# A change to a kernel

A Trainium2 kernel in raw Bass. Each change is traced through the code before it is run; then its result is given, and at the end why.

## The inputs

From the reference program:

~~~python
kernel_name = 'mk_conv_seq_d1_conv_nchw32_8a6eb4'
~~~

The reference program's inputs, by name, type and shape:

~~~text
x: float32 [8, 32, 512, 512]
L0_conv_w_yl: float32 [32, 32, 42, 42]
L0_conv_w_yh: float32 [32, 32, 3, 42, 42]
~~~

## The kernel

This version passes the check below. Lines that stand in the diff are not repeated here, as marked.

~~~python
from contextlib import ExitStack
import numpy as np
import concourse.bass as bass
from concourse import mybir
from concourse.alu_op_type import AluOpType as ALU
F32 = mybir.dt.float32
P = 128
BATCH, CHANNELS, SIZE = 8, 32, 512
IMAGES = BATCH * CHANNELS
ROW_RUN = SIZE // P
SEGS = SIZE // P
BANDS, COEFS = 2, 42
ROWS = BANDS * COEFS
NEAR, STEP3, TILE = 25, 16, 32
SLOTS = 8
TURNS = IMAGES // SLOTS
TURNS_BATCH = CHANNELS // SLOTS
GROUP = 4
# ... lines 19 to 31 stand in the diff
               -0.031582039318031156, 0.0005538422009938016, 0.004777257511010651, -0.00107730108499558])
TAPS = len(LO)
HI = LO[::-1] * np.where(np.arange(TAPS) % 2, -1.0, 1.0)
LEVELS = 4
def analysis(n, taps):
    out = (n + TAPS - 1) // 2
    pad = (2 * (out - 1) - n + TAPS) // 2
    m = np.zeros((out, n))
    for r in range(out):
        for k in range(TAPS):
            c = 2 * r + k - pad
            c = -1 - c if c < 0 else c
            c = 2 * n - 1 - c if c >= n else c
            m[r, c] += taps[k]
    return m
def synthesis(n, taps):
    m = np.zeros((2 * n + 2 - TAPS, n))
    for s in range(m.shape[0]):
        for r in range(n):
            k = s + TAPS - 2 - 2 * r
            if 0 <= k < TAPS:
                m[s, r] = taps[k]
    return m
def low(levels):
    a, s, sizes = np.eye(SIZE), np.eye(SIZE), [SIZE]
    for _ in range(levels):
        a = analysis(sizes[-1], LO) @ a
        s = s @ synthesis(a.shape[0], LO)[:sizes[-1]]
        sizes.append(a.shape[0])
    return a, s, sizes[-1]
A3H, A4, A3W = 0, 128, 464
SW, SH, EYE, NEG = 592, 1104, 1616, 1744
CONSTS = NEG + 32
def constants():
    a, s, n = low(LEVELS - 1)
    last = np.concatenate([analysis(n, t) for t in (LO, HI)])
    back = np.concatenate([s @ synthesis(COEFS, t)[:n] for t in (LO, HI)], axis=1)
    c = np.zeros((P, CONSTS))
    for g in range(SEGS):
        part = slice(TILE * g, TILE * g + TILE)
        near = slice(STEP3 * g, STEP3 * g + NEAR)
        for r in range(ROW_RUN):
            at = A3H + TILE * r
            c[part, at:at + NEAR] = a[near, P * g + r:P * g + P:ROW_RUN].T
        for m in range(GROUP):
            turned = TILE * ((g + m) % SEGS)
            c[turned:turned + NEAR, A4 + ROWS * m:A4 + ROWS * (m + 1)] = last[:, near].T
        at = A3W + TILE * g
        c[:, at:at + NEAR] = a[near, P * g:P * g + P].T
    c[:ROWS, SW:SW + SIZE] = back.T
    for r in range(ROW_RUN):
        c[:ROWS, SH + P * r:SH + P * r + P] = back[r::ROW_RUN].T
# ... lines 84 to 92 stand in the diff
        def sb(name, shape):
            return ctx.enter_context(nc.sbuf_tensor(name, shape, F32))
        def sem(name):
            return ctx.enter_context(nc.semaphore(name))
        def sems(name, n):
# ... lines 98 to 128 stand in the diff
        x_loaded = sems("x_loaded", SLOTS)
        h_done = sems("h_done", HALVES)
        h_begun = sem("h_begun")
        h_copied = sem("h_copied")
        t_done = sem("t_done")
        t_copied = sem("t_copied")
        w_done = sem("w_done")
        w_copied = sem("w_copied")
        c_done = sem("c_done")
# ... lines 138 to 149 stand in the diff
        picked = sems("picked", 2)
        s_done = sems("s_done", 2)
        s_copied = sems("s_copied", 2)
        o_done = sems("o_done", 2)
        added = sems("added", 2)
        x_stored = sems("x_stored", SLOTS)
        early_loaded = sems("early_loaded", EARLY)
        early_stored = sem("early_stored")
# ... lines 158 to 166 stand in the diff
            for c in range(SLOTS):
                sp.dma_start(x_sb[:, c], x_rows[c]).then_inc(x_loaded[c], 16)
            with sp.Fori(1, TURNS) as t:
                for c in range(SLOTS):
# ... lines 171 to 206 stand in the diff
            def refill(c, t, first):
                sp.wait_ge(x_stored[c], 16 * (t - (c < EARLY)))
                sp.dma_start(x_sb[:, c], x_rows[first + c]).then_inc(x_loaded[c], 16)
            def after_first(c):
                if 2 <= c < 2 + EARLY:
                    refill(c - 2, 2, IMAGES - 3 * SLOTS)
                elif c >= 2:
                    refill(c - 2, 1, IMAGES - 2 * SLOTS)
            def after_second(c):
                if c < 2:
                    refill(c + SLOTS - 2, 1, IMAGES - 2 * SLOTS)
                elif c >= 2 + EARLY:
                    refill(c - 2, 2, IMAGES - 3 * SLOTS)
            for c in range(0, SLOTS, 2):
                store(c, 0, IMAGES - SLOTS)
                store(c + 1, 0, IMAGES - SLOTS)
                after_first(c)
                after_first(c + 1)
            for c in range(0, SLOTS, 2):
                for d in (c, c + 1):
                    if d < EARLY:
                        sp.wait_ge(added[1], SLOTS + d + 2)
                        sp.dma_start(out_rows[IMAGES - 2 * SLOTS + d], early[d]).then_inc(early_stored, 16)
                    else:
                        store(d, 1, IMAGES - 2 * SLOTS)
                after_second(c)
                after_second(c + 1)
            with sp.Fori(2, TURNS - 1) as t:
                first = t * -SLOTS + (IMAGES - SLOTS)
                after = t * -SLOTS + (IMAGES - 2 * SLOTS)
                for c in range(0, SLOTS, 2):
                    store(c, t, first)
                    store(c + 1, t, first)
                    for d in (c, c + 1):
                        if d < 2:
                            refill(d + SLOTS - 2, t, first)
                        else:
                            refill(d - 2, t + 1, after)
            for c in range(0, SLOTS, 2):
                store(c, TURNS - 1, 0)
                store(c + 1, TURNS - 1, 0)
                for d in (c, c + 1):
                    if d < 2:
                        refill(d + SLOTS - 2, TURNS - 1, 0)
            sp.wait_ge(early_stored, 16 * EARLY)
            for c in range(SLOTS):
                sp.wait_ge(x_stored[c], 16 * (TURNS - (c < EARLY)))
# ... lines 254 to 261 stand in the diff
                for m in range(GROUP):
                    pe.wait_ge(x_loaded[GROUP * a + m], 16 * (t + 1))
                pe.wait_ge(h_copied, GROUP * n)
                pe.sem_inc(h_begun, 1)
                for r in range(ROW_RUN):
                    for g in range(SEGS):
                        part = slice(TILE * g, TILE * g + TILE)
                        for m in range(GROUP):
                            to = TILE * ((g + m) % SEGS)
                            last = nc.tensor.matmul(ps[to:to + TILE, m], const[part, A3H + TILE * r:A3H + TILE * r + TILE],
                                                    x_sb[part, GROUP * a + m, r], start=r == 0, stop=r == ROW_RUN - 1)
                last.then_inc(h_done[a], 1)
            def turn_stage(a, t, m):
                n = GROUP * (HALVES * t + a) + m
                pe.wait_ge(h_copied, n + 1)
                if m >= 2:
                    pe.wait_ge(t_copied, n - 1)
                else:
                    pe.wait_ge(t_copied, GROUP * (HALVES * t + a))
                for k in range(SEGS):
                    last = nc.tensor.matmul(ps[:, 4 + m % 2, ROWS * k:ROWS * k + ROWS], along_h[:, m, P * k:P * k + P],
                                            const[:, A4 + ROWS * m:A4 + ROWS * (m + 1)], start=True, stop=True)
                last.then_inc(t_done, 1)
            def w_stage(n, after=None):
                pe.wait_ge(t_copied, GROUP * n + GROUP)
                if after is not None:
                    pe.wait_ge(m_copied, STEPS * after + STEPS)
                for k in range(SEGS):
                    at = A3W + TILE * k
                    last = nc.tensor.matmul(ps[TILE * k:TILE * k + TILE, 6, 0:GROUP * ROWS], const[:, at:at + TILE],
                                            turned[:, k].rearrange("p m r -> p (m r)"), start=True, stop=True)
                last.then_inc(w_done, 1)
            def last_stage(n):
                pe.wait_ge(w_copied, n + 1)
                pe.wait_ge(c_copied, n)
                nc.tensor.matmul(ps[0:ROWS, 7, 0:GROUP * ROWS], const[:, A4:A4 + ROWS], third,
                                 start=True, stop=True).then_inc(c_done, 1)
            def channels_stage(v, b):
                if v == 0:
                    pe.wait_ge(c_copied, CHANNELS // GROUP * (b + 1))
# ... lines 302 to 308 stand in the diff
                last.then_inc(m_done, 1)
            def turn1(t, first=False, batch=None):
                for a in range(HALVES):
                    n = HALVES * t + a
                    h_stage(a, t)
                    before = not first or a > 0
                    if before:
                        w_stage(n - 1, after=batch if a else None)
                    turn_stage(a, t, 0)
                    if before:
                        last_stage(n - 1)
                    for m in range(1, GROUP):
                        turn_stage(a, t, m)
                        if batch is not None and a == 0:
                            channels_stage(2 * m - 2, batch)
                            channels_stage(2 * m - 1, batch)
            turn1(0, first=True)
            with pe.Fori(1, TURNS_BATCH) as t:
                turn1(t)
            with pe.Fori(1, BATCH) as b:
                turn1(TURNS_BATCH * b, batch=b - 1)
                with pe.Fori(1, TURNS_BATCH) as r:
                    turn1(TURNS_BATCH * b + r)
            w_stage(HALVES * TURNS - 1)
# ... lines 333 to 367 stand in the diff
                                            start=True, stop=True, is_transpose=True)
                last.then_inc(d_done, 1)
            def spread_stage(c, t):
                p, n = c % 2, SLOTS // 2 * t + c // 2
                pe.wait_ge(picked[p], n + 1)
                pe.wait_ge(s_copied[p], n + 1)
                nc.tensor.matmul(ps[0:ROWS, p], pick[:, p], const[:, SW:SW + SIZE],
                                 start=True, stop=True).then_inc(s_done[p], 1)
            def out_stage(c, t):
                p, n = c % 2, SLOTS * t + c
                pe.wait_ge(s_copied[p], SLOTS // 2 * t + c // 2 + 2)
                for half in range(2):
                    pe.wait_ge(added[half], n + 1)
                    for k in (2 * half, 2 * half + 1):
                        last = nc.tensor.matmul(ps[:, 2 + k], const[:, SH + P * k:SH + P * k + P], spread[:, p],
                                                start=True, stop=True)
                    last.then_inc(o_done[half], 1)
            def turn2(t, last=False, batch=None):
                for c in range(SLOTS):
                    if c < SLOTS - 1:
                        spread_stage(c + 1, t)
                    elif not last:
                        spread_stage(0, t + 1)
                    out_stage(c, t)
# ... lines 392 to 400 stand in the diff
                    turn2(TURNS_BATCH * k + r)
                turn2(TURNS_BATCH * k + TURNS_BATCH - 1, batch=k + 1)
            with pe.Fori(TURNS - TURNS_BATCH, TURNS - 1) as t:
                turn2(t)
            turn2(TURNS - 1, last=True)
# ... lines 406 to 414 stand in the diff
            def copy_c(n):
                i = (GROUP * n) & (CHANNELS - GROUP)
                act.wait_ge(c_done, n + 1)
                nc.scalar.copy(coef[0:ROWS, :, bass.ds(i, GROUP)],
                               ps[0:ROWS, 7, 0:GROUP * ROWS].rearrange("p (m r) -> p r m", m=GROUP),
                               ).then_inc(c_copied, 1)
# ... lines 421 to 427 stand in the diff
                for a in range(HALVES):
                    for m in range(GROUP):
                        copy_h(a, t, m)
                    if not first or a > 0:
                        copy_c(HALVES * t + a - 1)
                    if batch is not None and a == 0:
                        for v in range(STEPS):
                            copy_m(v, batch)
            turn1(0, first=True)
            with act.Fori(1, TURNS_BATCH) as t:
                turn1(t)
            with act.Fori(1, BATCH) as b:
                turn1(TURNS_BATCH * b, batch=b - 1)
                with act.Fori(1, TURNS_BATCH) as r:
                    turn1(TURNS_BATCH * b + r)
# ... lines 443 to 490 stand in the diff
                p, n = c % 2, SLOTS // 2 * t + c // 2
                act.wait_ge(s_done[p], n + 1)
                act.wait_ge(o_done[1], SLOTS * t + c)
                nc.scalar.copy(spread[0:ROWS, p], ps[0:ROWS, p]).then_inc(s_copied[p], 1)
            def turn2(t, last=False, batch=None):
                for c in range(SLOTS):
                    if batch is not None and 2 <= c <= 4:
                        copy_delta(2 * (c - 2), batch)
                        copy_delta(2 * (c - 2) + 1, batch)
                    if c < SLOTS - 2:
# ... lines 501 to 507 stand in the diff
                    elif not last:
                        copy_spread(0, t + 1)
# ... lines 510 to 518 stand in the diff
            with act.Fori(0, BATCH - 1) as k:
                with act.Fori(0, TURNS_BATCH - 1) as r:
                    turn2(TURNS_BATCH * k + r)
                turn2(TURNS_BATCH * k + TURNS_BATCH - 1, batch=k + 1)
            with act.Fori(TURNS - TURNS_BATCH, TURNS - 1) as t:
                turn2(t)
            turn2(TURNS - 1, last=True)
        @block.vector
        def _(dve):
            for a in range(2):
                dve.sem_inc(added[a], 1)
            nc.vector.memset(diag[:], 0.0).then_inc(diag_cleared, 1)
            def copy_turned(a, t, m):
                dve.wait_ge(t_done, GROUP * (HALVES * t + a) + m + 1)
                nc.vector.tensor_copy(turned[:, :, m], ps[:, 4 + m % 2, 0:SEGS * ROWS].rearrange("p (k r) -> p k r", k=SEGS),
                                      ).then_inc(t_copied, 1)
            def copy_w(n):
                dve.wait_ge(w_done, n + 1)
                nc.vector.tensor_copy(third, ps[:, 6, 0:GROUP * ROWS]).then_inc(w_copied, 1)
            def turn1(t, first=False):
                for a in range(HALVES):
                    if not first or a > 0:
                        copy_w(HALVES * t + a - 1)
                    for m in range(GROUP):
                        copy_turned(a, t, m)
            turn1(0, first=True)
# ... lines 545 to 571 stand in the diff
                    part = rows[:, 2 * half:2 * half + 2]
                    nc.vector.tensor_tensor(part, ps[:, 2 + 2 * half:4 + 2 * half], part,
                                            ALU.add).then_inc(added[half], 1)
            for c in range(SLOTS):
                add(c, 0, x_sb[:, c])
            for c in range(SLOTS):
                if c < EARLY:
                    dve.wait_ge(early_loaded[c], 16)
                    add(c, 1, early[c])
                else:
                    dve.wait_ge(x_loaded[c], 16 * (TURNS + 1))
                    add(c, 1, x_sb[:, c])
            with dve.Fori(2, TURNS) as t:
                for c in range(SLOTS):
                    dve.wait_ge(x_loaded[c], 16 * (TURNS + t - (c < EARLY)))
                    add(c, t, x_sb[:, c])
def kernel(x, L0_conv_w_yl, L0_conv_w_yh):
    import concourse.bacc as bacc
    from concourse.bass_utils import run_bass_kernel_spmd
    w = np.concatenate([np.asarray(L0_conv_w_yl)[:, :, None], np.asarray(L0_conv_w_yh)], axis=2)
    w = w.reshape(CHANNELS, CHANNELS, BANDS, BANDS, COEFS, COEFS)
    w = w.transpose(0, 1, 3, 4, 2, 5).reshape(CHANNELS, CHANNELS, LINES, Q, PARTS, U)
# ... lines 594 to 601 stand in the diff
    out = nc.dram_tensor("out", (BATCH, CHANNELS, SIZE, SIZE), F32, kind="ExternalOutput").ap()
    wavelet_mix_kernel(nc, *args, out)
    r = run_bass_kernel_spmd(nc, [arrays], core_ids=[0])
    return r.results[0]["out"]
~~~

## The check

Each version is built for the chip and then run in the instruction-level simulator with its race detector on. The run must end, and the outputs must be finite and agree with the reference within bounds. A version can fail by a data race, a semaphore race, a deadlock, NaN or inf, wrong values, a read of memory that it has not written, or a refusal by the build. The simulator fills memory that was never written with NaN and refuses most reads of bytes that still belong to an earlier tile.

## Change 1, to the kernel above

~~~diff
--- before.py
+++ after.py
@@ -19,13 +19,15 @@
 HALVES = SLOTS // GROUP
 Q = 4
 LINES = ROWS // Q
-STEPS = -(-LINES // 4)
 FULL = LINES // 4
+STEPS = FULL + 1
 U = 14
 PARTS = ROWS // U
-WBUFS = 3
+GROUP3 = PARTS // 2
 QB = Q * BATCH
 W_CHUNK = U * 4 * CHANNELS
+REST = (U, U // 2)
+REST_BANK = 4
 EARLY = 6
 LO = np.array([0.11154074335008017, 0.4946238903983854, 0.7511339080215775, 0.3152503517092432,
                -0.22626469396516913, -0.12976686756709563, 0.09750160558707936, 0.02752286553001629,
@@ -84,9 +86,11 @@
     c[:, EYE:EYE + P] = np.eye(P)
     c[:, NEG:NEG + 32] = -np.tile(np.eye(32), (4, 1))
     return c.astype(np.float32)
-def lines(v):
-    return 4 if v < FULL else LINES - 4 * FULL
-def wavelet_mix_kernel(nc, x, w_full, w_rest, consts, out):
+def lines(s):
+    return 4 if s else 1
+def first_row(s):
+    return 4 * Q * (s - 1) if s else 4 * Q * FULL
+def wavelet_mix_kernel(nc, x, w_full, w_left_in, consts, out):
     x_rows = x.rearrange("b i (p r) w -> (b i) p r w", r=ROW_RUN)
     out_rows = out.rearrange("b i (p r) w -> (b i) p r w", r=ROW_RUN)
     with ExitStack() as ctx:
@@ -98,31 +102,51 @@
             return [sem(f"{name}{i}") for i in range(n)]
         const = sb("const", [P, CONSTS])
         x_sb = sb("x_sb", [P, SLOTS, ROW_RUN, SIZE])
-        mix_sb = sb("mix_sb", [P, STEPS, BATCH, 4, ROWS])
+        mix_sb = sb("mix_sb", [P, STEPS, 4, ROWS, BATCH])
         pick = sb("pick", [P, 2, ROWS])
-        spread = sb("spread", [P, 2, SIZE])
+        now = sb("now", [P, 4, GROUP3 * U, BATCH])
+        assert 4 * GROUP3 * U * BATCH >= 2 * SIZE
+        first_stage = const[:, 0:Q * ROWS]
+        assert Q * ROWS <= SW
+        spread = now[:].rearrange("p l u b -> p (l u b)")[:, 0:2 * SIZE].rearrange("p (a w) -> p a w", a=2)
         IMAGE = ROW_RUN * SIZE
-        work = sb("work", [P, EARLY * IMAGE])
-        along_h = work[:, 0:GROUP * SIZE].rearrange("p (m w) -> p m w", m=GROUP)
-        at = GROUP * SIZE
+        RING = 2 * IMAGE + CHANNELS * ROWS
+        DIAG = RING + PARTS * W_CHUNK
+        WORK = DIAG + 2 * 4 * U * QB
+        work = sb("work", [P, WORK])
+        along_h = work[:, 0:IMAGE].rearrange("p (m w) -> p m w", m=GROUP)
+        at = IMAGE
         turned = work[:, at:at + SEGS * GROUP * ROWS].rearrange("p (k m r) -> p k m r", k=SEGS, m=GROUP)
         at += SEGS * GROUP * ROWS
         third = work[:, at:at + GROUP * ROWS]
-        at += GROUP * ROWS
-        coef = work[:, at:at + CHANNELS * ROWS].rearrange("p (r i) -> p r i", i=CHANNELS)
-        used = at + CHANNELS * ROWS
-        free = (EARLY * IMAGE - used) // IMAGE
-        early = work[:, :].rearrange("p (a r w) -> p a r w", a=EARLY, r=ROW_RUN)
-        early = [early[:, (e - free) % EARLY] for e in range(EARLY)]
-        both = sb("both", [P, WBUFS * W_CHUNK + 2 * 4 * U * QB])
-        w_sb = both[:, 0:WBUFS * W_CHUNK].rearrange("p (a n) -> p a n", a=WBUFS)
-        at = WBUFS * W_CHUNK
-        diag = both[:, at:at + 2 * 4 * U * QB].rearrange(
-            "p (a l u n) -> p a l u n", a=2, l=4, u=U)
-        delta = both[:, 0:2 * CHANNELS * ROWS].rearrange("p (a r) -> p a r", r=ROWS)
-        assert 2 * CHANNELS * ROWS <= at
-        stage = both[:, at:at + STEPS * Q * ROWS].rearrange("p (v r) -> p v r", v=STEPS)
+        assert at + GROUP * ROWS <= 2 * IMAGE
+        coef = work[:, 2 * IMAGE:RING].rearrange("p (r i) -> p r i", i=CHANNELS)
+        w_sb = work[:, RING:DIAG].rearrange("p (a n) -> p a n", a=PARTS)
+        w_left = work[:, RING + 4 * W_CHUNK:RING + 4 * W_CHUNK + ROWS * CHANNELS].rearrange(
+            "p (r o) -> p r o", o=CHANNELS)
+        assert ROWS * CHANNELS <= 2 * W_CHUNK
+        diag = work[:, DIAG:WORK].rearrange("p (a l u n) -> p a l u n", a=2, l=4, u=U)
+        early = [0, IMAGE] + [RING + IMAGE * e for e in range(EARLY - 2)]
+        early = [work[:, e:e + IMAGE].rearrange("p (r w) -> p r w", r=ROW_RUN) for e in early]
+        APART = -(-(RING + IMAGE * (EARLY - 2) - 2 * IMAGE) // ROWS)
+        at = 2 * IMAGE + (APART + CHANNELS) * ROWS
+        delta = work[:, 2 * IMAGE:at].rearrange("p (a r) -> p a r", r=ROWS)
+        assert at + STEPS * Q * ROWS <= WORK
+        stage = work[:, at:at + STEPS * Q * ROWS].rearrange("p (v r) -> p v r", v=STEPS)
         ps = ctx.enter_context(nc.psum_tensor("ps", [P, 8, 512], F32))
+        def diag_of(j):
+            return diag[:, j % 2, :, 0:REST[j] if j < 2 else U]
+        def lines_of(j):
+            if j < 2:
+                at = 4 * REST[0] * j
+                return mix_sb[:, 0, 0, at:at + 4 * REST[j]].rearrange("p (l u) b -> p l u b", l=4)
+            v, c = divmod(j - 2, PARTS)
+            return mix_sb[:, v + 1, :, U * c:U * c + U]
+        def left_of(j, l):
+            u = REST[j]
+            at = 4 * REST[0] * j + u * l
+            of = ps[32 * l:32 * l + 32, REST_BANK + j, 0:u * QB].rearrange("p (u q b) -> p q u b", q=Q, b=BATCH)
+            return mix_sb[0:CHANNELS, 0, :, at:at + u], of
         const_loaded = sem("const_loaded")
         cleared = sem("cleared")
         diag_cleared = sem("diag_cleared")
@@ -138,12 +162,17 @@
         c_copied = sem("c_copied")
         m_done = sem("m_done")
         m_copied = sem("m_copied")
-        w_loaded = sems("w_loaded", WBUFS)
+        left_loaded = sem("left_loaded")
+        w_loaded = sems("w_loaded", PARTS)
+        neg_begun = sem("neg_begun")
+        now_copied = sem("now_copied")
+        first_staged = sem("first_staged")
+        neg_done = sem("neg_done")
         low_built = sems("low_built", 2)
         high_built = sems("high_built", 2)
         mixed = sems("mixed", 2)
-        mixed_copied = sems("mixed_copied", 2)
-        first_staged = sem("first_staged")
+        mixed_copied = sem("mixed_copied")
+        left_copied = sem("left_copied")
         staged = sem("staged")
         d_done = sem("d_done")
         d_copied = sem("d_copied")
@@ -158,9 +187,8 @@
         block = ctx.enter_context(nc.Block())
         @block.gpsimd
         def _(pool):
-            nc.gpsimd.memset(mix_sb[:, FULL], 0.0).then_inc(cleared, 1)
+            nc.gpsimd.memset(mix_sb[:, 0], 0.0).then_inc(cleared, 1)
             nc.gpsimd.memset(pick[:], 0.0).then_inc(cleared, 1)
-            nc.gpsimd.memset(spread[:], 0.0).then_inc(cleared, 1)
         @block.sync
         def _(sp):
             sp.dma_start(const[:], consts).then_inc(const_loaded, 16)
@@ -171,36 +199,28 @@
                     if c % GROUP == 0:
                         sp.wait_ge(h_done[c // GROUP], t)
                     sp.dma_start(x_sb[:, c], x_rows[SLOTS * t + c]).then_inc(x_loaded[c], 16)
-            def load_w(c, v, weights):
-                sp.dma_start(w_sb[:, c % WBUFS, 0:weights.shape[-1]], weights).then_inc(w_loaded[c % WBUFS], 16)
-            def weights_used(c, v):
-                sp.wait_ge(mixed[c % 2], PARTS // 2 * v + c // 2 + 2)
+            def load_w(p):
+                sp.dma_start(w_sb[:, p % PARTS], w_full[p]).then_inc(w_loaded[p % PARTS], 16)
+            def pieces_mixed(j):
+                sp.wait_ge(mixed[j % 2], j // 2 + 1)
             def load_early(e):
                 sp.dma_start(early[e], x_rows[IMAGES - 2 * SLOTS + e]).then_inc(early_loaded[e], 16)
-            for c in range(WBUFS):
-                load_w(c, 0, w_full[c])
-            for e in range(free):
+            sp.dma_start(w_left, w_left_in).then_inc(left_loaded, 16)
+            for p in range(4):
+                load_w(p)
+            sp.wait_ge(t_done, TURNS * SLOTS)
+            load_early(0)
+            sp.wait_ge(c_done, TURNS * HALVES)
+            load_early(1)
+            for p in range(4, PARTS * FULL):
+                if p < PARTS:
+                    pieces_mixed(1)
+                else:
+                    pieces_mixed(p - PARTS + 2)
+                load_w(p)
+            for e in range(2, EARLY):
+                pieces_mixed(PARTS * (FULL - 1) + e - 1 + 2)
                 load_early(e)
-            for c in range(WBUFS, PARTS):
-                weights_used(c - WBUFS, 0)
-                load_w(c, 0, w_full[c])
-                sp.wait_ge(m_done, STEPS * BATCH)
-                load_early(free + c - WBUFS)
-            with sp.Fori(1, FULL) as v:
-                for c in range(PARTS):
-                    if c < WBUFS:
-                        weights_used(c + PARTS - WBUFS, v - 1)
-                    else:
-                        weights_used(c - WBUFS, v)
-                    load_w(c, v, w_full[PARTS * v + c])
-            for e in range(free + WBUFS, EARLY):
-                load_early(e)
-            for c in range(PARTS):
-                if c < WBUFS:
-                    weights_used(c + PARTS - WBUFS, FULL - 1)
-                else:
-                    weights_used(c - WBUFS, FULL)
-                load_w(c, FULL, w_rest[c])
             def store(c, t, first):
                 sp.wait_ge(added[1], SLOTS * t + c + 2)
                 sp.dma_start(out_rows[first + c], x_sb[:, c]).then_inc(x_stored[c], 16)
@@ -254,8 +274,8 @@
         @block.tensor
         def _(pe):
             for a in range(2):
-                pe.sem_inc(mixed[a], 1)
                 pe.sem_inc(o_done[a], 1)
+            pe.sem_inc(d_copied, 1)
             pe.wait_ge(const_loaded, 16)
             def h_stage(a, t):
                 n = HALVES * t + a
@@ -302,7 +322,7 @@
                 if v >= 2:
                     pe.wait_ge(m_copied, STEPS * b + v - 1)
                 for n in range(lines(v)):
-                    h = Q * (4 * v + n)
+                    h = first_row(v) + Q * n
                     last = nc.tensor.matmul(ps[:, 6 + v % 2, P * n:P * n + ROWS],
                                             coef[0:ROWS, h:h + Q].rearrange("p q i -> p (q i)"),
                                             const[0:ROWS, EYE:EYE + ROWS], start=True, stop=True, is_transpose=True)
@@ -333,35 +353,91 @@
             last_stage(HALVES * TURNS - 1)
             for v in range(STEPS):
                 channels_stage(v, BATCH - 1)
-            def mix(c, v, n):
-                a, wb = c % 2, c % WBUFS
-                w = w_sb[:, wb, 0:U * n * CHANNELS].rearrange("p (u l o) -> p u l o", u=U, l=n)
-                pe.wait_ge(low_built[a], PARTS // 2 * v + c // 2 + 1)
-                pe.wait_ge(high_built[a], PARTS // 2 * v + c // 2 + 1)
-                pe.wait_ge(mixed_copied[a], PARTS // 2 * v + c // 2 + 1)
-                for l in range(n):
-                    nc.tensor.matmul(ps[32 * l:32 * l + 32, a, 0:U * QB], const[:, NEG:NEG + CHANNELS],
-                                     diag[:, a, l].rearrange("p u n -> p (u n)"), start=True, stop=False)
-                pe.wait_ge(w_loaded[wb], 16 * (PARTS // WBUFS * v + c // WBUFS + 1))
-                for u in range(U):
-                    for l in range(n):
-                        last = nc.tensor.matmul(ps[32 * l:32 * l + 32, a, QB * u:QB * u + QB],
+            def take_away(g, i, n):
+                if i == 0:
+                    pe.wait_ge(now_copied, (n + 4) // 4 if type(n) is int else n)
+                else:
+                    pe.wait_ge(neg_done, n)
+                pe.sem_inc(neg_begun, 1)
+                for j in range(GROUP3):
+                    c, q = GROUP3 * g + j, (i + j) % Q
+                    part = slice(32 * q, 32 * q + 32)
+                    for l in range(4):
+                        to = ps[32 * l:32 * l + 32, c, 0:U * QB].rearrange("p (u q b) -> p q u b", q=Q, b=BATCH)
+                        last = nc.tensor.matmul(to[:, q], const[part, NEG:NEG + CHANNELS],
+                                                now[part, l, U * j:U * j + U], start=i == 0, stop=False)
+                last.then_inc(neg_done, 1)
+            def mix_left(j):
+                u_all = REST[j]
+                pe.wait_ge(low_built[j], 1)
+                pe.wait_ge(high_built[j], 1)
+                for l in range(4):
+                    nc.tensor.matmul(ps[32 * l:32 * l + 32, REST_BANK + j, 0:u_all * QB], const[:, NEG:NEG + CHANNELS],
+                                     diag_of(j)[:, l].rearrange("p u n -> p (u n)"), start=True, stop=False)
+                pe.wait_ge(left_loaded, 16)
+                for u in range(u_all):
+                    for l in range(4):
+                        last = nc.tensor.matmul(ps[32 * l:32 * l + 32, REST_BANK + j, QB * u:QB * u + QB],
+                                                w_left[:, 4 * REST[0] * j + u_all * l + u], diag[:, j, l, u],
+                                                start=False, stop=u == u_all - 1)
+                last.then_inc(mixed[j], 1)
+            def mix(c, v, columns):
+                a = c % 2
+                w = w_sb[:, c].rearrange("p (u l o) -> p u l o", u=U, l=4)
+                if columns.start == 0:
+                    pe.wait_ge(low_built[a], PARTS // 2 * v + c // 2 + 2)
+                    pe.wait_ge(high_built[a], PARTS // 2 * v + c // 2 + 2)
+                    pe.wait_ge(w_loaded[c], 16 * v + 16)
+                for u in columns:
+                    for l in range(4):
+                        last = nc.tensor.matmul(ps[32 * l:32 * l + 32, c, QB * u:QB * u + QB],
                                                 w[:, u, l], diag[:, a, l, u], start=False, stop=u == U - 1)
-                last.then_inc(mixed[a], 1)
+                if columns.stop == U:
+                    last.then_inc(mixed[a], 1)
+            def first_coefs(v):
+                pe.wait_ge(first_staged, v + 1)
+                pe.wait_ge(d_copied, v + 1)
+                for q in range(Q):
+                    last = nc.tensor.matmul(ps[0:ROWS, 6, P * q:P * q + P], first_stage[:, ROWS * q:ROWS * (q + 1)],
+                                            const[:, EYE:EYE + P], start=True, stop=True, is_transpose=True)
+                last.then_inc(d_done, 1)
+            early_half, late_half = range(0, U // 2), range(U // 2, U)
+            take_away(0, 0, 0)
+            take_away(0, 1, 1)
+            mix_left(0)
+            take_away(0, 2, 2)
+            mix_left(1)
+            take_away(0, 3, 3)
             with pe.Fori(0, FULL) as v:
-                for c in range(PARTS):
-                    mix(c, v, 4)
-            for c in range(PARTS):
-                mix(c, FULL, lines(FULL))
-            for a in range(2):
-                pe.wait_ge(mixed_copied[a], STEPS * PARTS // 2 + 1)
-            def coefs_stage(v, k, first=False):
-                if first:
-                    pe.wait_ge(first_staged, v + 1)
-                else:
-                    pe.wait_ge(staged, STEPS * (k - 1) + v + 1)
-                if v >= 2:
-                    pe.wait_ge(d_copied, STEPS * k + v - 1)
+                n = 8 * v + 4
+                mix(0, v, early_half)
+                pe.wait_ge(mixed_copied, 4 + PARTS * v)
+                pe.wait_ge(left_copied, 4)
+                take_away(1, 0, 2 * v + 2)
+                mix(0, v, late_half)
+                take_away(1, 1, n + 1)
+                mix(1, v, early_half)
+                take_away(1, 2, n + 2)
+                mix(1, v, late_half)
+                take_away(1, 3, n + 3)
+                mix(2, v, early_half)
+                mix(2, v, late_half)
+                first_coefs(v)
+                mix(3, v, early_half)
+                pe.wait_ge(mixed_copied, 4 + PARTS * v + GROUP3)
+                take_away(0, 0, 2 * v + 3)
+                mix(3, v, late_half)
+                take_away(0, 1, n + 5)
+                mix(4, v, early_half)
+                take_away(0, 2, n + 6)
+                mix(4, v, late_half)
+                take_away(0, 3, n + 7)
+                mix(5, v, early_half)
+                mix(5, v, late_half)
+            first_coefs(FULL)
+            def coefs_stage(v, k):
+                pe.wait_ge(staged, STEPS * (k - 1) + v + 1)
+                pe.wait_ge(d_copied, STEPS * k + v)
                 for q in range(Q):
                     last = nc.tensor.matmul(ps[0:ROWS, 6 + v % 2, P * q:P * q + P],
                                             stage[:, v, ROWS * q:ROWS * (q + 1)], const[:, EYE:EYE + P],
@@ -392,9 +468,8 @@
                     if batch is not None and 1 <= c <= 3:
                         coefs_stage(2 * (c - 1), batch)
                         coefs_stage(2 * (c - 1) + 1, batch)
-            for v in range(STEPS):
-                coefs_stage(v, 0, first=True)
-            pe.wait_ge(cleared, 3)
+            pe.wait_ge(cleared, 2)
+            pe.wait_ge(now_copied, 2 * FULL + 1)
             spread_stage(0, 0)
             with pe.Fori(0, BATCH - 1) as k:
                 with pe.Fori(0, TURNS_BATCH - 1) as r:
@@ -406,9 +481,8 @@
         @block.scalar
         def _(act):
             for a in range(2):
-                act.sem_inc(mixed_copied[a], 1)
                 act.sem_inc(s_copied[a], 1)
-            act.wait_ge(cleared, 3)
+            act.wait_ge(cleared, 2)
             def copy_h(a, t, m):
                 act.wait_ge(h_done[a], t + 1)
                 nc.scalar.copy(along_h[:, m], ps[:, m]).then_inc(h_copied, 1)
@@ -421,7 +495,7 @@
             def copy_m(v, b):
                 n = lines(v)
                 act.wait_ge(m_done, STEPS * b + v + 1)
-                nc.scalar.copy(mix_sb[:, v, b, 0:n],
+                nc.scalar.copy(mix_sb[:, v, 0:n, :, b],
                                ps[:, 6 + v % 2, 0:P * n].rearrange("p (l r) -> p l r", l=n)[:, :, 0:ROWS],
                                ).then_inc(m_copied, 1)
             def turn1(t, first=False, batch=None):
@@ -443,48 +517,60 @@
             copy_c(HALVES * TURNS - 1)
             for v in range(STEPS):
                 copy_m(v, BATCH - 1)
-            def build_high(c, v, n):
-                a = c % 2
-                act.wait_ge(mixed[a], PARTS // 2 * v + c // 2 + 1)
-                for q in range(Q - 1, Q):
-                    part = slice(32 * q, 32 * q + 32)
-                    src = mix_sb[part, v, :, 0:n, U * c:U * c + U].rearrange("p b l u -> p l u b")
-                    last = nc.scalar.copy(diag[part, a, 0:n, :, BATCH * q:BATCH * (q + 1)], src)
-                last.then_inc(high_built[a], 1)
-            def copy_mixed(c, v, n):
-                a = c % 2
-                act.wait_ge(mixed[a], PARTS // 2 * v + c // 2 + 2)
-                nc.scalar.copy(mix_sb[0:32 * n, v, :, :, U * c:U * c + U],
-                               ps[0:32 * n, a, 0:U * QB].rearrange("p (u q b) -> p b q u", q=Q, b=BATCH),
-                               ).then_inc(mixed_copied[a], 1)
+            def build_high(j):
+                a, part = j % 2, slice(32 * (Q - 1), 32 * Q)
+                if j >= 2:
+                    act.wait_ge(mixed[a], j // 2)
+                nc.scalar.copy(diag_of(j)[part, :, :, BATCH * (Q - 1):BATCH * Q], lines_of(j)[part]).then_inc(high_built[a], 1)
+            def copy_mixed(j):
+                act.wait_ge(mixed[j % 2], j // 2 + 1)
+                v, c = divmod(j - 2, PARTS)
+                nc.scalar.copy(mix_sb[:, v + 1, :, U * c:U * c + U],
+                               ps[:, c, 0:U * QB].rearrange("p (u q b) -> p q u b", q=Q, b=BATCH),
+                               ).then_inc(mixed_copied, 1)
+            def copy_left(j, l):
+                act.wait_ge(mixed[j], 1)
+                to, of = left_of(j, l)
+                nc.scalar.copy(to, of).then_inc(mixed_copied, 1)
+            def copy_delta(v, k):
+                n, h = lines(v), first_row(v)
+                bank = (6 + v % 2) if type(k) is not int else 6
+                act.wait_ge(d_done, STEPS * k + v + 1)
+                to = delta[0:ROWS, bass.ds(APART * (k & 1), CHANNELS), h:h + Q * n]
+                of = ps[0:ROWS, bank].rearrange("p (q l o) -> p o l q", q=Q, l=4)[:, :, 0:n]
+                nc.scalar.copy(to.rearrange("p o (l q) -> p o l q", q=Q), of).then_inc(d_copied, 1)
+            def copy_first(v):
+                if v:
+                    act.wait_ge(d_done, v)
+                else:
+                    act.wait_ge(left_copied, 4)
+                nc.scalar.copy(first_stage[:].rearrange("p (q r) -> p q r", q=Q), mix_sb[:, v, :, :, BATCH - 1],
+                               ).then_inc(first_staged, 1)
             act.wait_ge(diag_cleared, 1)
-            act.wait_ge(m_copied, STEPS * BATCH)
-            build_high(0, 0, 4)
-            build_high(1, 0, 4)
-            with act.Fori(0, FULL - 1) as v:
-                for c in range(PARTS):
-                    copy_mixed(c, v, 4)
-                    build_high((c + 2) % PARTS, v + (c + 2) // PARTS, 4)
-            for c in range(PARTS):
-                copy_mixed(c, FULL - 1, 4)
-                after = FULL - 1 + (c + 2) // PARTS
-                build_high((c + 2) % PARTS, after, lines(after))
-            for c in range(PARTS):
-                copy_mixed(c, FULL, lines(FULL))
-                if c + 2 < PARTS:
-                    build_high(c + 2, FULL, lines(FULL))
+            act.wait_ge(m_copied, STEPS * (BATCH - 1) + 1)
+            build_high(0)
+            build_high(1)
+            for j in range(2):
+                for l in range(2):
+                    copy_left(j, l)
+                if j == 0:
+                    act.wait_ge(m_copied, STEPS * BATCH)
+                build_high(j + 2)
+            copy_first(0)
+            for j in range(2, 2 + PARTS * FULL):
+                copy_mixed(j)
+                if j + 2 < 2 + PARTS * FULL:
+                    build_high(j + 2)
+                if (j - 2) % PARTS == PARTS - 1:
+                    copy_first((j - 2) // PARTS + 1)
+                if (j - 2) % PARTS == 2:
+                    copy_delta((j - 2) // PARTS, 0)
             def copy_stage(v, k):
-                nc.scalar.copy(stage[:, v], mix_sb[:, v, BATCH - 1 - k].rearrange("p q r -> p (q r)"),
+                nc.scalar.copy(stage[:, v].rearrange("p (q r) -> p q r", q=Q), mix_sb[:, v, :, :, BATCH - 1 - k],
                                ).then_inc(staged, 1)
-            def copy_delta(v, k):
-                n, h = lines(v), 4 * Q * v
-                act.wait_ge(d_done, STEPS * k + v + 1)
-                to = delta[0:ROWS, bass.ds(CHANNELS * (k & 1), CHANNELS), h:h + Q * n]
-                of = ps[0:ROWS, 6 + v % 2].rearrange("p (q l o) -> p o l q", q=Q, l=4)[:, :, 0:n]
-                nc.scalar.copy(to.rearrange("p o (l q) -> p o l q", q=Q), of).then_inc(d_copied, 1)
             def pick_image(c, t):
                 p, n = c % 2, SLOTS // 2 * t + c // 2
-                o = CHANNELS * ((t >> 2) & 1) + CHANNELS - SLOTS - SLOTS * (t & 3) + c
+                o = APART * ((t >> 2) & 1) + CHANNELS - SLOTS - SLOTS * (t & 3) + c
                 act.wait_ge(s_done[p], n)
                 nc.scalar.copy(pick[0:ROWS, p], delta[0:ROWS, o]).then_inc(picked[p], 1)
             def copy_spread(c, t):
@@ -501,7 +587,7 @@
                         pick_image(c + 2, t)
                     elif not last:
                         if batch is not None and c == SLOTS - 2:
-                            act.wait_ge(d_copied, STEPS * (batch + 1))
+                            act.wait_ge(d_copied, STEPS * (batch + 1) + 1)
                         pick_image(c + 2 - SLOTS, t + 1)
                     if c < SLOTS - 1:
                         copy_spread(c + 1, t)
@@ -510,9 +596,9 @@
                     if batch is not None and c <= 2:
                         copy_stage(2 * c, batch)
                         copy_stage(2 * c + 1, batch)
-            for v in range(STEPS):
-                copy_delta(v, 0)
-            act.wait_ge(d_copied, STEPS)
+            copy_delta(FULL, 0)
+            act.wait_ge(d_copied, STEPS + 1)
+            act.wait_ge(now_copied, 2 * FULL + 1)
             pick_image(0, 0)
             pick_image(1, 0)
             copy_spread(0, 0)
@@ -545,27 +631,44 @@
             with dve.Fori(1, TURNS) as t:
                 turn1(t)
             copy_w(HALVES * TURNS - 1)
-            def build_low(c, v, n):
-                a = c % 2
-                dve.wait_ge(mixed[a], PARTS // 2 * v + c // 2 + 1)
+            def build_low(j):
+                a = j % 2
+                if j >= 2:
+                    dve.wait_ge(mixed[a], j // 2)
                 for q in range(Q - 1):
                     part = slice(32 * q, 32 * q + 32)
-                    src = mix_sb[part, v, :, 0:n, U * c:U * c + U].rearrange("p b l u -> p l u b")
-                    last = nc.vector.tensor_copy(diag[part, a, 0:n, :, BATCH * q:BATCH * (q + 1)], src)
+                    last = nc.vector.tensor_copy(diag_of(j)[part, :, :, BATCH * q:BATCH * (q + 1)], lines_of(j)[part])
                 last.then_inc(low_built[a], 1)
+            def copy_left(j, l):
+                dve.wait_ge(mixed[j], 1)
+                to, of = left_of(j, l)
+                nc.vector.tensor_copy(to, of).then_inc(left_copied, 1)
+            def copy_now(n):
+                if n:
+                    dve.wait_ge(neg_done, 4 * n)
+                at = GROUP3 * U * (n % 2)
+                nc.vector.tensor_copy(now[:], mix_sb[:, n // 2 + 1, :, at:at + GROUP3 * U]).then_inc(now_copied, 1)
             dve.wait_ge(diag_cleared, 1)
-            with dve.Fori(0, FULL) as v:
-                dve.wait_ge(m_copied, STEPS * (BATCH - 1) + v + 1)
-                for c in range(PARTS):
-                    build_low(c, v, 4)
+            dve.wait_ge(m_copied, STEPS * (BATCH - 1) + 1)
+            build_low(0)
+            build_low(1)
             dve.wait_ge(m_copied, STEPS * BATCH)
-            for c in range(PARTS):
-                build_low(c, FULL, lines(FULL))
-            for a in range(2):
-                dve.wait_ge(mixed_copied[a], STEPS * PARTS // 2 + 1)
-            for v in range(STEPS):
-                nc.vector.tensor_copy(stage[:, v], mix_sb[:, v, BATCH - 1].rearrange("p q r -> p (q r)"),
-                                      ).then_inc(first_staged, 1)
+            copy_now(0)
+            for j in range(2):
+                for l in range(2, 4):
+                    copy_left(j, l)
+                build_low(j + 2)
+                if j == 0:
+                    copy_now(1)
+            for j in range(4, 2 + PARTS * FULL):
+                v, c = divmod(j - 2, PARTS)
+                if c == 1:
+                    copy_now(2 * v + 1)
+                if c == 4 and v + 1 < FULL:
+                    copy_now(2 * v + 2)
+                build_low(j)
+            dve.wait_ge(neg_done, 8 * FULL)
+            nc.vector.memset(spread, 0.0).then_inc(now_copied, 1)
             def add(c, t, rows):
                 for half in range(2):
                     dve.wait_ge(o_done[half], SLOTS * t + c + 2)
@@ -594,8 +697,8 @@
     w = w.transpose(2, 4, 3, 0, 5, 1)
     full = w[:4 * FULL].reshape(FULL, 4, PARTS, P, U, CHANNELS).transpose(0, 2, 3, 4, 1, 5)
     full = np.ascontiguousarray(full.reshape(FULL * PARTS, P, U * 4 * CHANNELS))
-    rest = np.ascontiguousarray(w[4 * FULL].reshape(PARTS, P, U * CHANNELS))
-    arrays = {"x": np.ascontiguousarray(x), "w_full": full, "w_rest": rest, "consts": constants()}
+    left = w[4 * FULL].transpose(1, 2, 0, 3, 4).reshape(P, ROWS * CHANNELS)
+    arrays = {"x": np.ascontiguousarray(x), "w_full": full, "w_left": np.ascontiguousarray(left), "consts": constants()}
     nc = bacc.Bacc("TRN2", target_bir_lowering=False, num_devices=1,
                    dynamic_dma_scratch_size=1024)
     args = [nc.dram_tensor(k, a.shape, F32, kind="ExternalInput").ap() for k, a in arrays.items()]
~~~

### Trace

1. Hunks in order.
- Constants: LINES = 21, FULL = 5, STEPS = 6, PARTS = 6, GROUP3 = 3, REST = (14, 7), REST_BANK = 4.
- `lines`/`first_row`: slot 0 becomes the single left-over line, at row 80.
- Buffers: `mix_sb` is re-laid; `now` also serves as `spread`; one `work` replaces `work` and `both`; `first_stage` lies over `const`.
- Semaphores: `left_loaded`, `neg_begun`, `now_copied`, `neg_done` and `left_copied` are new; `mixed_copied` becomes single; the initial increments change.
- Pool: memsets of `mix_sb[:, 0]` and `pick`.
- SP: new weight and early load order.
- PE: `take_away`, `mix_left`, split `mix`, `first_coefs`.
- ACT: `copy_left`, `copy_mixed`, `copy_first`, `copy_delta` on bank 6.
- DVE: `copy_now`, `copy_left`, `build_low`, final memset.
- Host: `w_left` replaces `w_rest`.

2. Space in bytes per partition. const 7104, x_sb 65536, mix_sb 64512, pick 672, now 5376. `work`: RING = 4096 + 2688 = 6784, DIAG = 6784 + 10752 = 17536, WORK = 21120 floats = 84480. The sum is 227680. With the 1024 scratch it is 228704 against 229376, so it fits.

3. Overlays inside `work`. turned and third end at 3728, under 4096. APART = ceil(10880/84) = 130, so odd delta is 15016..17704 and stage ends at 19720. Early images 2 to 5 cover 6784..14976, below 15016. Even delta is exactly coef, which PE has finished reading once m_done is full. `w_left` is 13952..16640, slots 4 and 5; loads 4 and 5 wait `pieces_mixed(1)`. These are disjoint or ordered.

4. SP. early[0] waits t_done 256, the last read of along_h; early[1] waits c_done 64, the last read of third. Load p ≥ 6 waits for piece j = p - 4, the last user of slot p % 6. early[2] waits j = 27 (c = 1) and covers slots 0 and 1; early[5] waits j = 30 (c = 4) and covers slots 3 and 4. Matmuls complete in program order, as the Trainium skill's TensorE page states, so one parity's count also covers the piece before it.

5. Are the left-over values right? w[20] is (PARTS, Q, i, U, o); transpose(1, 2, 0, 3, 4) gives (Q i) by (84, 32), matching `w_left[:, 56j + u_all*l + u]`. The output columns of quadrant l go to partitions 0:32 from row 56j + u_all*l. `copy_left(j)` waits mixed[j], which follows both builds of j, so the rows it overwrites have been read. ACT takes l = 0, 1 and DVE l = 2, 3, in different quadrants.

6. PSUM accumulation. `take_away(g, 0)` starts banks 3g..3g+2, with q = (i + j) % 4, so one call puts one row tile in each bank. Calls i = 1..3 wait neg_done for the earlier calls. `start=False` afterwards overwrites clear bits and adds on set ones. Bank reuse: group 1 waits mixed_copied 4 + 6v and left_copied 4; group 0 of the next trip waits 7 + 6v. No bank is restarted before its copy.

7. Counts, first trip: take-aways bring neg_done to 4 and mix_left brings mixed to 1, 1. `mix(0, 0)` wants low_built[0] ≥ 2, given by j = 0 and j = 2. `copy_now(1)` waits neg_done 4; take_away(1, 0) wants now_copied 2. `copy_now(2)` waits 8, reached after take_away(1, 3). Middle trip, v = 1: take_away(1, 0) wants now_copied 4, from copy_now(3), which waits neg_done 12; PE reached that at the end of v = 0.

8. Last trip, v = 4: take_away(0, 0) wants now_copied 11, but copy_now runs only ten times. The eleventh increment is the memset, which waits neg_done 40; take_away(1, 3) supplies it with n + 3 = 39 already met. The trip goes through, and banks 0..2 receive values that nobody reads. ACT later writes `spread` only after s_done, behind those reads of now. No deadlock.

9. d_copied: PE adds 1, then first_coefs(v) wants v + 1 and copy_delta(v, 0) supplies the next. For v >= 2 the later coefs_stage wait of 6k + v is the old rule shifted by that 1. The `k=0` copies all read bank 6, where first_coefs writes.

10. Now the moved reads for staging. Formerly DVE copied mix_sb to stage after `dve.wait_ge(mixed_copied[a], STEPS * PARTS // 2 + 1)`, ordering it after ACT's writes. That wait is gone. Now ACT itself runs `copy_first(v)`, reading all of `mix_sb[:, v, :, :, BATCH - 1]`, with only `act.wait_ge(d_done, v)` or `act.wait_ge(left_copied, 4)`.

11. Who writes those bytes? For v = 1, `copy_mixed(2..7)` on ACT. The trip j = 7 issues copy_mixed(7), build_high(9), copy_first(1). build_high waits mixed[1] ≥ 4, a PE increment that does not depend on copy_mixed(7) completing. d_done ≥ 1 is first_coefs(0), earlier still. mixed_copied ≥ 10 is awaited by PE only, in the next trip. So nothing orders the write by copy_mixed(7) of rows 70..83 before the read.

12. The same for v = 0: copy_left(1, 0) and copy_left(1, 1) on ACT increment mixed_copied, but left_copied counts only DVE's four copies. build_high(3) waits mixed[1] ≥ 1, which precedes these copies. copy_first(0) reads their bytes with no completion wait.

13. Does ACT's queue order suffice? Issue order is not completion: the Trainium skill's VectorE page says a same-engine read after a write needs a semaphore, and reports a stale read for a ScalarE result too. It also measured that one intervening DVE op hides the effect, and build_high lies between here, so values may well survive; that is no ordering wait. Elsewhere ACT waits on its own m_copied before build_high and on its own d_copied before pick_image, so this program otherwise treats such pairs as needing one.

14. Weighing. Capacity, overlays, counts and host layout close. The open place is copy_first reading ACT's own copy_left and copy_mixed output, with no wait on mixed_copied; it is met first at copy_first(0). The forecast is a data race on mix_sb reported by the detector. The remaining doubt is whether the detector accepts queue order on one engine.

Verdict before the run: it fails with a data race (chance of passing: 27 in 100).

### Result

The version failed with a data race.

~~~text
RaceCondition: Single-core race (core 0)
READ(mix_sb) without proper synchronization with prior op WRITE(mix_sb) which is Activation instruction #371, but this READ is only synchronized with Activation instructions through #370.
Prior Instruction I-2895 : ACT TensorCopy wait:S[mixed0]>=1 out=[dt.float32@mix_sb_set:[[16128, 32], [672, 4], [1, 112]]] in=[dt.float32@ps_set+2048:[[4096, 32], [8, 4], [32, 14], [1, 8]]]  update:S[mixed_copied]++1
Current Instruction I-2908 : ACT TensorCopy wait:S[left_copied]>=4 out=[dt.float32@const_set:[[1776, 128], [1, 336]]] in=[dt.float32@mix_sb_set+7:[[16128, 128], [8, 336]]]  update:S[first_staged]++1
~~~

## Trying a fix

Steps 10 to 13 found it: #371, awaiting mixed0, is copy_left(0, 0) writing slot 0 of mix_sb; I-2908 is copy_first(0), awaiting only left_copied. A repair can supply 4 + PARTS * v of mixed_copied inside copy_first, covering every v and later copy_stage reads.

~~~diff
--- before.py
+++ after.py
@@ -545,4 +545,5 @@
                 else:
                     act.wait_ge(left_copied, 4)
+                act.wait_ge(mixed_copied, 4 + PARTS * v)
                 nc.scalar.copy(first_stage[:].rearrange("p (q r) -> p q r", q=Q), mix_sb[:, v, :, :, BATCH - 1],
                                ).then_inc(first_staged, 1)
~~~

ACT has issued exactly 4 + 6v increments of mixed_copied before copy_first(v), so the wait covers all its own writes and cannot deadlock. At v = 5 it asks 34 and also orders the last bank copies before first_coefs(5), hence before spread_stage and out_stage. The remaining risk is a hidden fault, such as mix following take_away's row tiles without a neg_done wait, or wrong values. The recounted waits make passing likely. Chance of passing: 83 in 100.

The patched version deadlocked.

~~~text
DeadlockException: Deadlock detected!
simulate(): machine quiescent with 21 timeline(s) still parked — deadlock:
  core 0 I-1904: parked on SemWait { wait: SyncWait { sync_type: semaphore, id: 131, ant_name: Some("now_copied"), wait_mode: sem_ge_reg, wait_value: None, wait_reg: Some("PE_tmp_1901") }, receive_overhead_ns: 12 }
  core 0 I-196: parked on SemWait { wait: SyncWait { sync_type: semaphore, id: 139, ant_name: Some("mixed1"), wait_mode: sem_ge_imm, wait_value: Some(15), wait_reg: None }, receive_overhead_ns: 0 }
  core 0 I-3041: parked on SemWait { wait: SyncWait { sync_type: semaphore, id: 139, ant_name: Some("mixed1"), wait_mode: sem_ge_imm, wait_value: Some(15), wait_reg: None }, receive_overhead_ns: 8 }
  core 0 I-3043: parked on DeviceAcquire { device: Engine { engine: Activation, component: WAIT_STAGE }, role: OTHER, parts: DeviceParts { mask: 65535, mode: 0 } }
[cut]
~~~

### A second try, on top of the first

The first race is gone: the run now reaches the last trip, where a fault it hid shows. The message, cut after four timelines, names PE awaiting now_copied and two waits for mixed1 >= 15, which fit SP's pieces_mixed(29) and ACT's copy_mixed(29). At v = 4 `take_away(0, 0, 2 * v + 3)` wants now_copied 11. copy_now gives ten; the eleventh is the memset, placed after build_low(31), which waits mixed[1] >= 15. That comes from the late half of mix(3), behind the same take_away. Step 8 counted neg_done 40 and left out build_low(31). Since no piece follows trip 4, the cure is to omit its four take_away(0, ...) calls; moving the memset forward would keep unread, unfinished accumulation groups. The peeled trip has an int v, so take_away must take its now_copied count directly.

~~~diff
--- before.py
+++ after.py
@@ -356,5 +356,5 @@
             def take_away(g, i, n):
                 if i == 0:
-                    pe.wait_ge(now_copied, (n + 4) // 4 if type(n) is int else n)
+                    pe.wait_ge(now_copied, n)
                 else:
                     pe.wait_ge(neg_done, n)
@@ -403,5 +403,5 @@
                 last.then_inc(d_done, 1)
             early_half, late_half = range(0, U // 2), range(U // 2, U)
-            take_away(0, 0, 0)
+            take_away(0, 0, 1)
             take_away(0, 1, 1)
             mix_left(0)
@@ -409,5 +409,5 @@
             mix_left(1)
             take_away(0, 3, 3)
-            with pe.Fori(0, FULL) as v:
+            def trip(v, last=False):
                 n = 8 * v + 4
                 mix(0, v, early_half)
@@ -426,13 +426,20 @@
                 mix(3, v, early_half)
                 pe.wait_ge(mixed_copied, 4 + PARTS * v + GROUP3)
-                take_away(0, 0, 2 * v + 3)
+                if not last:
+                    take_away(0, 0, 2 * v + 3)
                 mix(3, v, late_half)
-                take_away(0, 1, n + 5)
+                if not last:
+                    take_away(0, 1, n + 5)
                 mix(4, v, early_half)
-                take_away(0, 2, n + 6)
+                if not last:
+                    take_away(0, 2, n + 6)
                 mix(4, v, late_half)
-                take_away(0, 3, n + 7)
+                if not last:
+                    take_away(0, 3, n + 7)
                 mix(5, v, early_half)
                 mix(5, v, late_half)
+            with pe.Fori(0, FULL - 1) as v:
+                trip(v)
+            trip(FULL - 1, last=True)
             first_coefs(FULL)
             def coefs_stage(v, k):
~~~

PE now finishes mix(3) to mix(5) of trip 4 without the memset, so build_low(31) and copy_mixed(29) proceed. neg_done ends at 4 + 4 * 8 + 4 = 40, exactly what the memset awaits, and now_copied still reaches 11 before spread_stage. first_staged 6 orders the last copies before banks are reused. The new risk is a miscount in the peeled trip; a hidden fault in the second phase, which has not yet run, weighs more. Chance of passing: 85 in 100.

The patched version passed the check.

The run confirms that the two patches together pass; the patched version was not run on a chip. It cures both faults. The peeled trip gives up the single PE loop body and four `take_away(0, ...)` calls whose results nobody reads. By the code, moving the `memset` ahead of `build_low(30)` would also break the circle. The peel was not run without the wait.

## Why change 1 failed

The rule that decides the race comes from the message and the Trainium skill's VectorE page: program order on one engine does not complete a write before a later read. Before the change DVE did the first staging, and its waits on both `mixed_copied` counts ordered it behind ACT's writes.

Chip harm from this pair is unclear. Several ACT instructions lie between the two. The page measured stale reads for consecutive instructions, and one intervening DVE op removed them. That is an observation about timing, not a wait that orders the read.

The second fault, the deadlock, would stall a chip. Its rule: an increment placed after one engine's loop cannot serve a wait on which that loop's own progress depends.

The trace in hindsight. The forecast was right. Steps 10 to 12 decided it; step 12 picked the copies of piece 1, while the message names piece 0. The result settles step 14's doubt: the detector does not accept ACT queue order.

Step 8 is false, as the first try's deadlock shows: "The trip goes through" and "No deadlock." It checked the `memset`'s own wait and passed over the builds that precede it in DVE's order. The patched version drops the wait for that last increment from the trip. Step 14's claim that the "counts" close is false for the same reason.

To carry over. When staging moves onto the engine that also wrote the buffer, check that the read waits on that engine's own completion count, or on an increment that is ordered after those writes complete, or that an explicit drain lies between. When a semaphore's last increment sits after a loop, check that no wait inside another engine's loop needs that increment while the first loop depends on that engine.
